# A change to a kernel

A Trainium2 kernel in raw Bass. Each change is traced through the code before it is run; then its result is given, and at the end why.

## The inputs

From the reference program:

~~~python
kernel_name = 'mk_prb_d1_jaxref_r8_0d6f52'
_drawn_inputs = setup_inputs
def setup_inputs(seed: int=0):
    np.random.seed(seed)
    _w = jnp.asarray
    def _L0_attn_setup():
        import jax, jax.numpy as jnp
        import numpy as np
        DIM_IN, DIM_K, DIM_V, N_QUERY = (128, 128, 128, 8)
        def _kaiming_uniform(key, shape):
            fan_in = shape[-2] if len(shape) > 1 else shape[-1]
            gain = 1.0 / np.sqrt(3.0)
            bound = gain * np.sqrt(3.0 / fan_in)
            return jax.random.uniform(key, shape, jnp.float32, -bound, bound)
        key = jax.random.key(seed)
        kx, kq, kk, kv, ko = jax.random.split(key, 5)
        x = jax.random.normal(kx, (4, 256, DIM_IN), dtype=jnp.float32)
        proj_q = _kaiming_uniform(kq, (N_QUERY, DIM_IN, DIM_K))
        proj_k = _kaiming_uniform(kk, (DIM_IN, DIM_K))
        proj_v = _kaiming_uniform(kv, (DIM_IN, DIM_V))
        proj_o = _kaiming_uniform(ko, (N_QUERY, DIM_IN, DIM_V))
        return {'x': x, 'proj_q': proj_q, 'proj_k': proj_k, 'proj_v': proj_v, 'proj_o': proj_o}
    _L0_attn_in = _L0_attn_setup()
    def _L0_ffn_setup():
        import jax, jax.numpy as jnp
        import numpy as np
        A, M, H = (4, 128, 128)
        E, N = (8, 512)
        key = jax.random.key(seed)
        kx, k1, k2 = jax.random.split(key, 3)
        x = jax.random.normal(kx, (A, M, H), dtype=jnp.float32)
        w1 = jax.random.normal(k1, (E, H, N), dtype=jnp.float32) * 0.02
        w2 = jax.random.normal(k2, (E, N, H), dtype=jnp.float32) * 0.02
        return {'x': x, 'w1': w1, 'w2': w2}
    _L0_ffn_in = _L0_ffn_setup()
    _d = {'L0_attn_x': _L0_attn_in['x'], 'L0_attn_proj_q': _L0_attn_in['proj_q'], 'L0_attn_proj_k': _L0_attn_in['proj_k'], 'L0_attn_proj_v': _L0_attn_in['proj_v'], 'L0_attn_proj_o': _L0_attn_in['proj_o'], 'L0_ffn_w1': _L0_ffn_in['w1'], 'L0_ffn_w2': _L0_ffn_in['w2']}
    _x0 = _d['L0_attn_x']
    _d['L0_attn_x'] = jax.random.normal(jax.random.fold_in(jax.random.key(seed), 1), (8, 1024, 128), dtype=_x0.dtype)
    del _x0
    return _d
def setup_inputs(seed=0):
    import zlib
    import numpy as np
    out = dict(_drawn_inputs(seed))
    spreads = {}
    factors = {}
    for name, (base, spread) in spreads.items():
        noise = np.random.default_rng([zlib.crc32(name.encode()), seed]).standard_normal(out[name].shape)
        drawn = base * np.exp(spread * noise) if base else spread * noise
        out[name] = jnp.asarray(drawn.astype(out[name].dtype))
    for name, factor in factors.items():
        out[name] = (out[name] * factor).astype(out[name].dtype)
    return out
~~~

## The kernel

This version passes the check below. Parts that the changes do not touch are left out, as marked.

~~~python
import math
import concourse.bass as bass
from concourse import mybir
from contextlib import ExitStack
F32, F16, U32 = mybir.dt.float32, mybir.dt.float16, mybir.dt.uint32
ALU = mybir.AluOpType
ACT = mybir.ActivationFunctionType
AX_X, AX_XY = mybir.AxisListType.X, mybir.AxisListType.XY
P = 128
EPS = 1e-5
TINY = 2.0 ** -100
EXPONENT = 0x7F800000
LOG_BOOST = math.log(16.0)
def attention_ffn(nc, x, wq, wk, wv, wo, w1, w2, out):
    B, N, D = x.shape
    H = wq.shape[0]
    E, _, M = w1.shape
    assert D == P and N == 1024 and H == 8 and M == 512
    NT = N // P
    HT = NT // 2
    TILES = B * NT
    PAIRS = B * H
    BLOCKS = 2 * PAIRS
    UNITS = 4 * BLOCKS
    PERIODS = UNITS + 8
    MC = M // P
    YW = P + 2
    BANK = 512
    SB = 5
    PR = 4
    RING = 12
    KEEP = 3 * NT
    AHEAD = NT + 1
# ... lines 34 to 36 left out
    with ctx:
        def sb(name, shape, dt):
            return ctx.enter_context(nc.sbuf_tensor(name, shape, dt))
        def pb(name, shape, dt=F32):
            return ctx.enter_context(nc.psum_tensor(name, shape, dt))
        def sem(name):
            return ctx.enter_context(nc.semaphore(name))
        xacc = sb("xacc", [P, TILES, D], F32)
        xn_hi = sb("xn_hi", [P, KEEP, D], F16)
        xn_lo = sb("xn_lo", [P, KEEP, D], F16)
# ... lines 47 to 59 left out
        f_hi = sb("f_hi", [P, D], F16)
        f_lo = sb("f_lo", [P, D], F16)
# ... lines 62 to 65 left out
        inv_scale = sb("inv_scale", [P, 3], F32)
# ... lines 67 to 69 left out
        g_hi = sb("g_hi", [P, 2, BANK], F16)
        g_lo = sb("g_lo", [P, 2, BANK], F16)
# ... lines 72 to 91 left out
        s_ps = pb("s_ps", [P, SB * BANK])
        t_ps = pb("t_ps", [P, BANK])
        turn_ps = pb("turn_ps", [P, BANK])
        misc = pb("misc", [P, BANK])
# ... lines 96 to 102 left out
        amax_ready, amax_spread, scales_a, scales, hi_ready, weights_ready = (
            sem(n) for n in ("amax_ready", "amax_spread", "scales_a", "scales", "hi_ready", "weights_ready"))
        ln_stats, ln_mean, ln_var, ln_rstd, ln_xn32, ln_hi, xn_ready = (
            sem(n) for n in ("ln_stats", "ln_mean", "ln_var", "ln_rstd", "ln_xn32", "ln_hi", "xn_ready"))
        xT_ps, xT_ready = sem("xT_ps"), sem("xT_ready")
        g_ps, g_hi_ready, g_lo_ready = sem("g_ps"), sem("g_hi_ready"), sem("g_lo_ready")
        high_done, keys_max, turned, max_found, rowed, bias_ready = (
            sem(n) for n in ("high_done", "keys_max", "turned", "max_found", "rowed", "bias_ready"))
        scores_ready, exp_done, p_hi_ready, p_lo_ready = (
            sem(n) for n in ("scores_ready", "exp_done", "p_hi_ready", "p_lo_ready"))
        pv_done, t_hi_ready, t_lo_ready = sem("pv_done"), sem("t_hi_ready"), sem("t_lo_ready")
        y_ps, y_recip, y_scaled, y_added = sem("y_ps"), sem("y_recip"), sem("y_scaled"), sem("y_added")
        ffn_ps, ffn_scaled, ffn_added = sem("ffn_ps"), sem("ffn_scaled"), sem("ffn_added")
        w1_turned, w1_evacuated, f_ps, f_copied = (
            sem(n) for n in ("w1_turned", "w1_evacuated", "f_ps", "f_copied"))
        stored = sem("stored")
        block = ctx.enter_context(nc.Block())
        def x_hi(tile, count=1):
            return xT[:, 0, (tile % KEEP) * P:(tile % KEEP + count) * P]
        def x_lo(tile, count=1):
            return xT[:, 1, (tile % KEEP) * P:(tile % KEEP + count) * P]
        def batch_tile(k):
            return (k // (2 * H)) * NT
        def query_tile(k):
            return batch_tile(k) + (k % 2) * HT
        def head(k):
            return (k // 2) % H
        def banks(u):
            return (2 * u) % SB, (2 * u + 1) % SB
        def bank(n, count=1):
            return s_ps[:, n * BANK:(n + count) * BANK]
        def parted(u):
            return banks(u)[0] == SB - 1
        def ffn_tile(n):
            pair, at = divmod(n, 8)
            if at == 1:
                tile = pair - 2 if pair < PAIRS - NT else PAIRS - NT - 2 + 2 * (pair - (PAIRS - NT))
            elif at == 5 and pair >= PAIRS - NT:
                tile = PAIRS - NT - 1 + 2 * (pair - (PAIRS - NT))
            else:
                return None
            return tile if 0 <= tile < TILES else None
        def turn_tile(n):
            pair, at = divmod(n, 8)
            return pair + NT if at == 5 and pair + NT < TILES else None
        def ln_tile(pair):
            return pair + AHEAD if 0 <= pair and pair + AHEAD < TILES else None
        @block.sync
        def _(sp):
            sp.dma_start(wkv[:, 0, :], wk).then_inc(kv_in, 16)
            sp.dma_start(wkv[:, 1, :], wv).then_inc(kv_in, 16)
            sp.dma_start(xacc[:, 0:AHEAD, :], x_tiles[:, 0:AHEAD, :]).then_inc(x_in, 16)
            sp.dma_start(w1_sb[:, :, :], w1.rearrange("e h n -> h e n")).then_inc(w1_in, 16)
            sp.dma_start(w2_sb[:, :, :, :], w2.rearrange("e (c p) d -> p e c d", p=P)).then_inc(w2_in, 16)
            sp.dma_start(xacc[:, AHEAD:TILES, :], x_tiles[:, AHEAD:TILES, :]).then_inc(x_in2, 16)
            for b in range(B):
                for half in range(2):
                    k = 2 * (b * H + H - 1) + half
                    first = query_tile(k)
                    sp.wait_ge(ffn_added, first + HT)
                    sp.wait_ge(y_added, 2 * k + 2)
                    sp.dma_start(out_tiles[:, first:first + HT, :], xacc[:, first:first + HT, :]).then_inc(stored, 16)
            sp.wait_ge(stored, 16 * 2 * B)
        @block.gpsimd
        def _(pool):
# ... lines 168 to 182 left out
            def spread_max(n):
                pool.wait_ge(amax_ready, n + 1)
                pool.partition_all_reduce(amax_all[:, n:n + 1], amax[:, n:n + 1], P, bass.bass_isa.ReduceOp.max)\
                    .then_inc(amax_spread, 1)
            spread_max(0)
            def p_low(u):
                pool.wait_ge(p_hi_ready, u + 1)
                pool.tensor_tensor(pr_lo[:, u % RING, :], pr32[:, u % PR, :], pr_hi[:, u % RING, :], ALU.subtract)\
                    .then_inc(p_lo_ready, 1)
            def add_head(k, g, ffn_adds):
                tile = query_tile(k) + 2 * g
                acc = xacc[:, tile:tile + 2, :]
                if ffn_adds >= 1:
                    pool.wait_ge(ffn_added, ffn_adds)
                if k >= 1 or g >= 1:
                    pool.wait_ge(y_added, 2 * k + g)
                pool.wait_ge(y_scaled, 2 * k + g + 1)
                pool.tensor_tensor(acc, acc, y_tmp[:, g, :, :], ALU.add).then_inc(y_added, 1)
            def add_ffn(tile, head_adds):
                acc = xacc[:, tile, :]
                pool.wait_ge(y_added, head_adds)
                pool.wait_ge(ffn_scaled, tile + 1)
                pool.tensor_tensor(acc, acc, ffn_tmp[:, :], ALU.add).then_inc(ffn_added, 1)
            head_adds = ffn_adds = 0
            for n in range(PERIODS + 2):
                k, at = divmod(n, 4)
                if 1 <= n <= UNITS:
                    p_low(n - 1)
                if n == 2:
                    spread_max(1)
                if n == 7:
                    spread_max(2)
                if at == 3 and 0 <= k - 2 < BLOCKS:
                    add_head(k - 2, 0, ffn_adds)
                    head_adds += 1
                if at == 0 and 0 <= k - 3 < BLOCKS:
                    add_head(k - 3, 1, ffn_adds)
                    head_adds += 1
                if (tile := ffn_tile(n - 1)) is not None:
                    add_ffn(tile, head_adds)
                    ffn_adds += 1
                if n % 8 == 0 and (tile := ln_tile(n // 8 - 1)) is not None:
                    pool.wait_ge(ln_var, tile - AHEAD + 2)
                    pool.tensor_tensor(rstd[:, AHEAD:AHEAD + 1], var_eps[:, AHEAD:AHEAD + 1],
                                       minus_half[:, 0:1], ALU.pow).then_inc(ln_rstd, 1)
                if n % 8 == 4 and (tile := ln_tile(n // 8 - 1)) is not None:
                    pool.wait_ge(ln_hi, tile + 1)
                    pool.tensor_tensor(xn_lo[:, tile % KEEP, 1:D], xn32[:, 0, 1:D], xn_hi[:, tile % KEEP, 1:D],
                                       ALU.subtract).then_inc(xn_ready, 1)
        @block.scalar
        def _(act):
            act.dma_start(wq_sb, wq.rearrange("h d k -> d h k")).then_inc(q_in, 16)
            act.dma_start(wo_sb, wo.rearrange("h d v -> d h v")).then_inc(o_in, 16)
            act.wait_ge(transposed, 2)
            act.activation(wqT, s_ps[:, 0:N].rearrange("p (h k) -> p h k", h=H), ACT.Copy).then_inc(evacuated, 1)
            act.wait_ge(transposed, 3)
            act.activation(woT, s_ps[:, N:2 * N], ACT.Copy).then_inc(evacuated, 1)
            act.wait_ge(folded, 2)
            act.activation(c32[:, :], s_ps[:, N:2 * N], ACT.Copy).then_inc(c_copied, 1)
            for e in range(E):
                act.wait_ge(w1_turned, e + 1)
                act.activation(w1T[:, e, :], (s_ps[:, 4 * BANK:5 * BANK], misc[:, :])[e % 2], ACT.Copy)\
                   .then_inc(w1_evacuated, 1)
                if e == 1:
                    act.wait_ge(scales, 1)
                    act.activation(a_hi[:, :, :], s_ps[:, 0:N].rearrange("p (h k) -> p h k", h=H), ACT.Copy,
                                   scale=inv_scale[:, 0:1]).then_inc(hi_ready, 1)
            def g_high(k):
                act.wait_ge(g_ps, k + 1)
                act.activation(g_hi[:, k % 2, :], misc[:, :], ACT.Copy).then_inc(g_hi_ready, 1)
            def exponentials(u):
                act.wait_ge(scores_ready, u + 1)
                if u >= PR:
                    act.wait_ge(p_lo_ready, u - PR + 1)
                if parted(u):
                    act.activation(pr32[:, u % PR, BANK:N], bank(SB - 1), ACT.Exp, bias=boost[:, 0:1], scale=scale[:, 0:1])
                    act.activation(pr32[:, u % PR, 0:BANK], bank(0), ACT.Exp, bias=boost[:, 0:1], scale=scale[:, 0:1])\
                       .then_inc(exp_done, 1)
                else:
                    act.activation(pr32[:, u % PR, :], bank(banks(u)[0], 2), ACT.Exp, bias=boost[:, 0:1],
                                   scale=scale[:, 0:1]).then_inc(exp_done, 1)
            def p_high(u):
                act.wait_ge(exp_done, u + 1)
                if u >= RING:
                    act.wait_ge(pv_done, (u - RING) // 4 + 1)
                act.activation(pr_hi[:, u % RING, :], pr32[:, u % PR, :], ACT.Copy).then_inc(p_hi_ready, 1)
            def t_high(k):
                act.wait_ge(pv_done, k + 1)
                if k >= 1:
                    act.wait_ge(y_ps, 2 * k)
                act.activation(t_hi[:, :], t_ps[:, :], ACT.Copy).then_inc(t_hi_ready, 1)
            g_high(0)
            for n in range(PERIODS):
                k, at = divmod(n, 4)
                if at == 1 and k + 1 < BLOCKS:
                    g_high(k + 1)
                if 1 <= n <= UNITS:
                    exponentials(n - 1)
                if at == 1 and 0 <= k - 2 < BLOCKS:
                    t_high(k - 2)
                if 1 <= n <= UNITS:
                    p_high(n - 1)
                if n == 4:
                    act.wait_ge(scales, 2)
                    act.activation(c_hi[:, :, 0:P], c32[:, :].rearrange("p (h k) -> p h k", h=H), ACT.Copy,
                                   scale=inv_scale[:, 1:2]).then_inc(hi_ready, 1)
        @block.tensor
        def _(pe):
            def three_pass(dst, lhs_hi, lhs_lo, rhs_hi, rhs_lo, start=True, stop=True):
                pe.matmul(dst, lhs_hi, rhs_hi, start=start, stop=False)
                pe.matmul(dst, lhs_hi, rhs_lo, start=False, stop=False)
                return pe.matmul(dst, lhs_lo, rhs_hi, start=False, stop=stop)
            pe.wait_ge(consts, 7)
            pe.wait_ge(kv_in, 32)
            for n in range(2):
                last = pe.matmul(t_ps[:, n * P:(n + 1) * P], wkv[:, n, :], centre[:, :], start=True, stop=True)
            last.then_inc(transposed, 1)
            pe.wait_ge(q_in, 16)
            for h in range(H):
                last = pe.matmul(s_ps[:, h * P:(h + 1) * P], wq_sb[:, h, :], centre[:, :], start=True, stop=True)
            last.then_inc(transposed, 1)
            pe.wait_ge(o_in, 16)
            for h in range(H):
                last = pe.matmul(s_ps[:, N + h * P:N + (h + 1) * P], wo_sb[:, h, :], ident[:, :], start=True, stop=True)
            last.then_inc(transposed, 1)
            pe.wait_ge(kv_ready, 1)
            pe.wait_ge(evacuated, 1)
            for h in range(H):
                last = pe.matmul(s_ps[:, h * P:(h + 1) * P], wqT[:, h, :], wkvT[:, 0:P], start=True, stop=True)
            last.then_inc(folded, 1)
            pe.wait_ge(evacuated, 2)
            for n in range(2):
                last = pe.matmul(s_ps[:, N + n * BANK:N + (n + 1) * BANK], wkvT[:, P:2 * P],
                                 woT[:, n * BANK:(n + 1) * BANK], start=True, stop=True)
            last.then_inc(folded, 1)
            pe.wait_ge(w1_in, 16)
            for e in range(E):
                if e >= 2:
                    pe.wait_ge(w1_evacuated, e - 1)
                for c in range(MC):
                    dst = (s_ps[:, 4 * BANK + c * P:4 * BANK + (c + 1) * P], misc[:, c * P:(c + 1) * P])[e % 2]
                    last = pe.matmul(dst, w1_sb[:, e, c * P:(c + 1) * P], centre[:, :], start=True, stop=True)
                last.then_inc(w1_turned, 1)
            for t in range(NT):
                pe.wait_ge(xn_ready, t + 1)
                if t == HT:
                    pe.wait_ge(xT_ready, HT)
                at = (t % HT) * 2 * P
                pe.transpose(turn16[:, at:at + P], xn_hi[:, t, :], ident16[:, :])
                last = pe.transpose(turn16[:, at + P:at + 2 * P], xn_lo[:, t, :], ident16[:, :])
                if t % HT == HT - 1:
                    last.then_inc(xT_ps, 1)
            def project(k):
                tile = query_tile(k)
                pe.wait_ge(xT_ready, tile + HT)
                three_pass(misc[:, :], a_hi[:, head(k), :], a_lo[:, head(k), :], x_hi(tile, HT), x_lo(tile, HT))\
                    .then_inc(g_ps, 1)
            def high_pass(u):
                k, j = divmod(u, 4)
                if j == 0:
                    pe.wait_ge(g_hi_ready, k + 1)
                    pe.wait_ge(xT_ready, batch_tile(k) + NT)
                queries = g_hi[:, k % 2, j * P:(j + 1) * P]
                for n, at in enumerate(banks(u)):
                    if u - 3 + n >= 0:
                        pe.wait_ge(exp_done, u - 3 + n + 1)
                    keys = batch_tile(k) + (0 if at == min(banks(u)) else HT)
                    for i in range(HT):
                        last = pe.matmul(s_ps[:, at * BANK + i * P:at * BANK + (i + 1) * P], x_hi(keys + i), queries,
                                         start=i == 0, stop=False, skip_group_check=True)
                last.then_inc(high_done, 1)
            def low_passes(u):
                k, j = divmod(u, 4)
                if j == 0:
                    pe.wait_ge(g_lo_ready, k + 1)
                pe.wait_ge(bias_ready, u + 1)
                q_hi, q_lo = g_hi[:, k % 2, j * P:(j + 1) * P], g_lo[:, k % 2, j * P:(j + 1) * P]
                for at in banks(u):
                    keys = batch_tile(k) + (0 if at == min(banks(u)) else HT)
                    for i in range(HT):
                        dst = s_ps[:, at * BANK + i * P:at * BANK + (i + 1) * P]
                        pe.matmul(dst, x_hi(keys + i), q_lo, start=False, stop=False, skip_group_check=True)
                        last = pe.matmul(dst, x_lo(keys + i), q_hi, start=False, stop=True, skip_group_check=True)
                last.then_inc(scores_ready, 1)
            def turn_keys_max(u):
                pe.wait_ge(keys_max, u + 1)
                if u >= 1:
                    pe.wait_ge(bias_ready, u)
                if parted(u):
                    pe.transpose(turn16[:, P:2 * P], key_max[:, u % 2, 1, :], ident16[:, :])
                pe.transpose(turn16[:, 0:P], key_max[:, u % 2, 0, :], ident16[:, :]).then_inc(turned, 1)
            def max_to_row(u):
                pe.wait_ge(max_found, u + 1)
                pe.matmul(turn_ps[:, 2 * P:3 * P], minus_max[:, u % 2, :], ident16[:, :], start=True, stop=True)\
                  .then_inc(rowed, 1)
            def weigh(k, t):
                if t == 0:
                    pe.wait_ge(p_lo_ready, 4 * k + 4)
                    if k == 0:
                        pe.wait_ge(f_copied, 1)
                    else:
                        pe.wait_ge(t_lo_ready, k)
                tile = (batch_tile(k) + t) % KEEP
                at = (4 * k) % RING
                p_hi, p_lo = pr_hi[:, at:at + 4, t * P:(t + 1) * P], pr_lo[:, at:at + 4, t * P:(t + 1) * P]
                done = three_pass(t_ps[:, :].rearrange("p (j c) -> p j c", j=4), xn_hi[:, tile, :], xn_lo[:, tile, :],
                                  p_hi, p_lo, start=t == 0, stop=t == NT - 1)
                if t == NT - 1:
                    done.then_inc(pv_done, 1)
            def fold_ffn(e):
                if e == 0:
                    pe.wait_ge(w2_in, 16)
                    pe.wait_ge(w1_evacuated, E)
                for c in range(MC):
                    last = pe.matmul(t_ps[:, 0:D], w1T[:, e, c * P:(c + 1) * P], w2_sb[:, e, c, :],
                                     start=e == 0 and c == 0, stop=e == E - 1 and c == MC - 1)
                if e == E - 1:
                    last.then_inc(f_ps, 1)
            def chunk(s):
                if 2 <= s < 2 + E:
                    fold_ffn(s - 2)
                k, i = divmod(s - 12, 8)
                if 0 <= k < BLOCKS:
                    if i < 6:
                        weigh(k, i)
                    if i == 6:
                        weigh(k, 6)
                        weigh(k, 7)
            def head_out(k, g):
                c_h, c_l = c_hi[:, head(k), :], c_lo[:, head(k), :]
                for q in range(2):
                    cols = slice((2 * g + q) * P, (2 * g + q + 1) * P)
                    last = three_pass(misc[:, q * 256:q * 256 + YW], t_hi[:, cols], t_lo[:, cols], c_h, c_l)
                last.then_inc(y_ps, 1)
            def work_on_misc(n):
                k, at = divmod(n, 4)
                if at == 0 and k + 1 < BLOCKS:
                    if k >= 3:
                        pe.wait_ge(y_scaled, 2 * (k - 3) + 2)
                    else:
                        pe.wait_ge(g_lo_ready, k + 1)
                    project(k + 1)
                if at == 1:
                    if k + 1 < BLOCKS:
                        pe.wait_ge(g_lo_ready, k + 2)
                    if (tile := ffn_tile(n)) is not None:
                        pe.wait_ge(weights_ready, 3)
                        three_pass(misc[:, 0:D], x_hi(tile), x_lo(tile), f_hi[:, :], f_lo[:, :]).then_inc(ffn_ps, 1)
                    if (tile := turn_tile(n)) is not None:
                        pe.wait_ge(xn_ready, tile + 1)
                        pe.transpose(misc16[:, 0:P], xn_hi[:, tile % KEEP, :], ident16[:, :])
                        pe.transpose(misc16[:, P:2 * P], xn_lo[:, tile % KEEP, :], ident16[:, :]).then_inc(xT_ps, 1)
                if at == 2 and 0 <= k - 2 < BLOCKS:
                    if (tile := ffn_tile(n - 1)) is not None:
                        pe.wait_ge(ffn_scaled, tile + 1)
                    if (tile := turn_tile(n - 1)) is not None:
                        pe.wait_ge(xT_ready, tile + 1)
                    if k == 2:
                        pe.wait_ge(weights_ready, 2)
                    pe.wait_ge(t_lo_ready, k - 1)
                    head_out(k - 2, 0)
                if at == 3 and 0 <= k - 2 < BLOCKS:
                    pe.wait_ge(y_scaled, 2 * (k - 2) + 1)
                    head_out(k - 2, 1)
            pe.wait_ge(weights_ready, 1)
            pe.wait_ge(w1_evacuated, E)
            project(0)
            for n in range(PERIODS):
                if n < UNITS:
                    high_pass(n)
                if 1 <= n <= UNITS:
                    low_passes(n - 1)
                chunk(2 * n)
                if n < UNITS:
                    turn_keys_max(n)
                chunk(2 * n + 1)
                if n < UNITS:
                    max_to_row(n)
                work_on_misc(n)
        @block.vector
        def _(dve):
            dve.memset(xn_hi[:, :, 0:1], 1.0).then_inc(slot_set, 1)
            dve.memset(xn_lo[:, :, 0:1], 0.0).then_inc(slot_set, 1)
            dve.memset(boost[:, :], LOG_BOOST).then_inc(slot_set, 1)
            dve.memset(c_hi[:, :, P:YW], 0.0).then_inc(slot_set, 1)
# ... lines 468 to 471 left out
            def tile_mean(slot):
                dve.bn_aggr(mean_var[:, slot, :], stats[:, slot, :]).then_inc(ln_mean, 1)
            def normalise(tile, slot, row):
                dve.tensor_scalar(xn32[:, row, 1:D], xacc[:, tile, 1:D], mean_var[:, slot, 0:1],
                                  rstd[:, slot:slot + 1], ALU.subtract, ALU.mult).then_inc(ln_xn32, 1)
            def split_high(tile, tiles, count):
                dve.wait_ge(ln_xn32, count)
                at = tile % KEEP
                dve.tensor_copy(xn_hi[:, at:at + tiles, 1:D], xn32[:, 0:tiles, 1:D]).then_inc(ln_hi, tiles)
            def find_amax(n, source):
                dve.tensor_reduce(amax[:, n:n + 1], source, AX_X, ALU.max, apply_absolute_value=True)\
                   .then_inc(amax_ready, 1)
            def power_of_two(n):
                dve.wait_ge(amax_spread, n + 1)
                dve.tensor_scalar_max(amax_floor[:, n:n + 1], amax_all[:, n:n + 1], TINY).then_inc(scales_a, 1)
                dve.wait_ge(scales_a, 2 * n + 1)
                dve.tensor_scalar(scale[:, n:n + 1].bitcast(U32), amax_floor[:, n:n + 1].bitcast(U32), EXPONENT, None,
                                  ALU.bitwise_and).then_inc(scales_a, 1)
                dve.wait_ge(scales_a, 2 * n + 2)
                dve.reciprocal(inv_scale[:, n:n + 1], scale[:, n:n + 1]).then_inc(scales, 1)
                dve.wait_ge(scales, n + 1)
            dve.wait_ge(transposed, 1)
            dve.tensor_copy(wkvT[:, :], t_ps[:, 0:2 * P]).then_inc(kv_ready, 1)
            dve.wait_ge(x_in, 16)
            for t in range(AHEAD):
# ... lines 497 to 510 left out
            dve.tensor_tensor(xn_lo[:, 0:AHEAD, 1:D], xn32[:, 0:AHEAD, 1:D], xn_hi[:, 0:AHEAD, 1:D], ALU.subtract)\
               .then_inc(xn_ready, AHEAD)
            dve.wait_ge(hi_ready, 1)
            dve.scalar_tensor_tensor(out=a_lo[:, :, :], in0=s_ps[:, 0:N].rearrange("p (h k) -> p h k", h=H),
                                     scalar=inv_scale[:, 0:1], in1=a_hi[:, :, :],
                                     op0=ALU.mult, op1=ALU.subtract).then_inc(weights_ready, 1)
            for n in range(2):
                dve.wait_ge(xT_ps, n + 1)
                dve.tensor_copy(xT[:, :, n * BANK:(n + 1) * BANK].rearrange("p k (t c) -> p k t c", c=P),
                                turn16.rearrange("p (t k c) -> p k t c", k=2, c=P)).then_inc(xT_ready, HT)
            def g_low(k):
                dve.wait_ge(g_hi_ready, k + 1)
                dve.tensor_tensor(g_lo[:, k % 2, :], misc[:, :], g_hi[:, k % 2, :], ALU.subtract).then_inc(g_lo_ready, 1)
            def max_of_keys(u):
                dve.wait_ge(high_done, u + 1)
                if parted(u):
                    dve.tensor_reduce(key_max[:, u % 2, 1, :], bank(SB - 1).rearrange("p (t q) -> p q t", q=P), AX_X, ALU.max)
                    dve.tensor_reduce(key_max[:, u % 2, 0, :], bank(0).rearrange("p (t q) -> p q t", q=P), AX_X, ALU.max)\
                       .then_inc(keys_max, 1)
                else:
                    dve.tensor_reduce(key_max[:, u % 2, 0, :], bank(banks(u)[0], 2).rearrange("p (t q) -> p q t", q=P),
                                      AX_X, ALU.max).then_inc(keys_max, 1)
            def find_max(u):
                dve.wait_ge(turned, u + 1)
                width = 2 * P if parted(u) else P
                dve.tensor_reduce(minus_max[:, u % 2, 0:1], turn16[:, 0:width], AX_X, ALU.max, negate=True)\
                   .then_inc(max_found, 1)
            def place_bias(u):
                k, j = divmod(u, 4)
                dve.wait_ge(rowed, u + 1)
                if j == 0:
                    dve.wait_ge(g_lo_ready, k + 1)
                dve.tensor_copy(g_lo[0:1, k % 2, j * P:(j + 1) * P], turn_ps[0:1, 2 * P:3 * P]).then_inc(bias_ready, 1)
            def t_low(k):
                dve.wait_ge(t_hi_ready, k + 1)
                dve.tensor_tensor(t_lo[:, :], t_ps[:, :], t_hi[:, :], ALU.subtract).then_inc(t_lo_ready, 1)
            def scale_head(k, g):
                count = 2 * k + g + 1
                y = misc[:, :].rearrange("p (q c) -> p q c", c=256)
                dve.wait_ge(y_ps, count)
                dve.reciprocal(recip[:, :], y[:, :, P]).then_inc(y_recip, 1)
                if count > 2:
                    dve.wait_ge(y_added, count - 2)
                dve.wait_ge(y_recip, count)
                dve.scalar_tensor_tensor(out=y_tmp[:, g, :, :], in0=y[:, :, 0:D], scalar=scale[:, 1:2],
                                         in1=recip[:, :].unsqueeze(2).to_broadcast([P, 2, D]),
                                         op0=ALU.mult, op1=ALU.mult).then_inc(y_scaled, 1)
            def scale_ffn(tile):
                dve.wait_ge(ffn_ps, tile + 1)
                if tile >= 1:
                    dve.wait_ge(ffn_added, tile)
                dve.tensor_scalar(ffn_tmp[:, :], misc[:, 0:D], scale[:, 2:3], None, ALU.mult).then_inc(ffn_scaled, 1)
            def copy_turned(tile):
                at = (tile % KEEP) * P
                dve.wait_ge(xT_ps, tile - NT + 3)
                dve.tensor_copy(xT[:, :, at:at + P], misc16[:, 0:2 * P].rearrange("p (k c) -> p k c", k=2))\
                   .then_inc(xT_ready, 1)
            def early_work(n):
                pair, at = divmod(n, 8)
                if n % 4 == 1 and n // 4 + 1 < BLOCKS:
                    g_low(n // 4 + 1)
                if at == 4 and (tile := ln_tile(pair)) is not None:
                    if pair == 0:
                        dve.wait_ge(x_in2, 16)
                    dve.bn_stats(stats[:, AHEAD, :], xacc[:, tile, :]).then_inc(ln_stats, 1)
                if at == 6 and (tile := ln_tile(pair)) is not None:
                    dve.wait_ge(ln_stats, tile + 1)
                    tile_mean(AHEAD)
                if at == 7 and (tile := ln_tile(pair)) is not None:
                    dve.wait_ge(ln_mean, tile + 1)
                    dve.tensor_scalar_add(var_eps[:, AHEAD:AHEAD + 1], mean_var[:, AHEAD, 1:2], EPS).then_inc(ln_var, 1)
                if at == 2 and (tile := ln_tile(pair - 1)) is not None:
                    dve.wait_ge(ln_rstd, tile + 1)
                    dve.wait_ge(xn_ready, tile)
                    normalise(tile, AHEAD, 0)
                if at == 3 and (tile := ln_tile(pair - 1)) is not None:
                    split_high(tile, 1, tile + 1)
                if n == 3:
                    power_of_two(1)
                if n == 5:
                    dve.wait_ge(f_ps, 1)
                    dve.tensor_copy(f32w[:, :], t_ps[:, 0:D]).then_inc(f_copied, 1)
                if n == 8:
                    power_of_two(2)
                    dve.tensor_scalar(f_hi[:, :], f32w[:, :], inv_scale[:, 2:3], None, ALU.mult).then_inc(hi_ready, 1)
                if n == 11:
                    dve.wait_ge(hi_ready, 3)
                    dve.scalar_tensor_tensor(out=f_lo[:, :], in0=f32w[:, :], scalar=inv_scale[:, 2:3], in1=f_hi[:, :],
                                             op0=ALU.mult, op1=ALU.subtract).then_inc(weights_ready, 1)
            def late_work(n):
                k, at = divmod(n, 4)
                if at == 1 and 0 <= k - 2 < BLOCKS:
                    t_low(k - 2)
                if (tile := ffn_tile(n)) is not None:
                    scale_ffn(tile)
                if (tile := turn_tile(n)) is not None:
                    copy_turned(tile)
                if at == 2 and 0 <= k - 2 < BLOCKS:
                    scale_head(k - 2, 0)
                if at == 3 and 0 <= k - 2 < BLOCKS:
                    scale_head(k - 2, 1)
                if n == 1:
                    dve.wait_ge(c_copied, 1)
                    find_amax(1, c32[:, :])
                if n == 6:
                    dve.wait_ge(f_copied, 1)
                    find_amax(2, f32w[:, :])
                if n == 5:
                    dve.wait_ge(hi_ready, 2)
                    dve.scalar_tensor_tensor(out=c_lo[:, :, 0:P], in0=c32[:, :].rearrange("p (h k) -> p h k", h=H),
                                             scalar=inv_scale[:, 1:2], in1=c_hi[:, :, 0:P],
                                             op0=ALU.mult, op1=ALU.subtract).then_inc(weights_ready, 1)
            g_low(0)
            for n in range(PERIODS):
                if n < UNITS:
                    max_of_keys(n)
                early_work(n)
                if n < UNITS:
                    find_max(n)
                    place_bias(n)
                late_work(n)
_INS = ['L0_attn_x', 'L0_attn_proj_q', 'L0_attn_proj_k', 'L0_attn_proj_v', 'L0_attn_proj_o', 'L0_ffn_w1', 'L0_ffn_w2']
def kernel(**inputs):
    import numpy as _np
    import concourse.bacc as _bacc
    from concourse import mybir as _mybir
    from concourse.bass_utils import run_bass_kernel_spmd as _run
    nc = _bacc.Bacc("TRN2", target_bir_lowering=False, num_devices=1)
    arrays, args = {}, []
    for name in _INS:
        a = _np.ascontiguousarray(inputs[name])
        arrays[f"in_{name}_dram"] = a
        args.append(nc.dram_tensor(f"in_{name}_dram", a.shape, _mybir.dt.from_np(a.dtype), kind="ExternalInput").ap())
    shape = inputs['L0_attn_x'].shape
    args.append(nc.dram_tensor("out_0_dram", shape, _mybir.dt.float32, kind="ExternalOutput").ap())
    attention_ffn(nc, *args)
    r = _run(nc, [arrays], core_ids=[0])
    return r.results[0]["out_0_dram"]
~~~

## The check

Each version is built for the chip and then run in the instruction-level simulator with its race detector on. The run must end, and the outputs must be finite and agree with the reference within bounds. A version can fail by a data race, a semaphore race, a deadlock, NaN or inf, wrong values, a read of memory that it has not written, or a refusal by the build. The simulator fills memory that was never written with NaN and refuses most reads of bytes that still belong to an earlier tile. The race detector takes semaphore waits and drains, with what follows from them, as order. Queue order serves between TensorE's matmuls and transposes, except in the row-tile case below; on another engine it does not order a compute instruction's write after an earlier compute instruction's read, whatever the distance. It also counts as data races, when nothing orders them, two engines on one PSUM bank and 32-partition quadrant, reads included; two matmuls from different row tiles of one tiling mode into one bank and quadrant; and two Pool instructions in which different Q7 cores both read or both write the same 16 partitions, the cores being counted from each operand's start partition. A wait on an engine's compute instruction covers its earlier compute instructions. Most reads of SBUF or PSUM bytes last written under another tensor's name are refused, padding included.

## Change 1, to the kernel above

~~~diff
--- before.py
+++ after.py
@@ -22,7 +22,7 @@
     PAIRS = B * H
     BLOCKS = 2 * PAIRS
     UNITS = 4 * BLOCKS
-    PERIODS = UNITS + 8
+    PERIODS = UNITS + 9
     MC = M // P
     YW = P + 2
     BANK = 512
@@ -206,16 +206,14 @@
             head_adds = ffn_adds = 0
             for n in range(PERIODS + 2):
                 k, at = divmod(n, 4)
-                if 1 <= n <= UNITS:
-                    p_low(n - 1)
                 if n == 2:
                     spread_max(1)
                 if n == 7:
                     spread_max(2)
-                if at == 3 and 0 <= k - 2 < BLOCKS:
-                    add_head(k - 2, 0, ffn_adds)
+                if at == 0 and 0 <= k - 3 < BLOCKS:
+                    add_head(k - 3, 0, ffn_adds)
                     head_adds += 1
-                if at == 0 and 0 <= k - 3 < BLOCKS:
+                if at == 1 and 0 <= k - 3 < BLOCKS:
                     add_head(k - 3, 1, ffn_adds)
                     head_adds += 1
                 if (tile := ffn_tile(n - 1)) is not None:
@@ -229,6 +227,8 @@
                     pool.wait_ge(ln_hi, tile + 1)
                     pool.tensor_tensor(xn_lo[:, tile % KEEP, 1:D], xn32[:, 0, 1:D], xn_hi[:, tile % KEEP, 1:D],
                                        ALU.subtract).then_inc(xn_ready, 1)
+                if 1 <= n <= UNITS:
+                    p_low(n - 1)
         @block.scalar
         def _(act):
             act.dma_start(wq_sb, wq.rearrange("h d k -> d h k")).then_inc(q_in, 16)
@@ -274,12 +274,12 @@
             g_high(0)
             for n in range(PERIODS):
                 k, at = divmod(n, 4)
-                if at == 1 and k + 1 < BLOCKS:
-                    g_high(k + 1)
+                if at == 1 and 0 <= k - 2 < BLOCKS:
+                    t_high(k - 2)
                 if 1 <= n <= UNITS:
                     exponentials(n - 1)
-                if at == 1 and 0 <= k - 2 < BLOCKS:
-                    t_high(k - 2)
+                if at == 2 and k + 1 < BLOCKS:
+                    g_high(k + 1)
                 if 1 <= n <= UNITS:
                     p_high(n - 1)
                 if n == 4:
@@ -337,33 +337,36 @@
                 pe.wait_ge(xT_ready, tile + HT)
                 three_pass(misc[:, :], a_hi[:, head(k), :], a_lo[:, head(k), :], x_hi(tile, HT), x_lo(tile, HT))\
                     .then_inc(g_ps, 1)
-            def high_pass(u):
+            def high_pass(u, half):
                 k, j = divmod(u, 4)
-                if j == 0:
+                if j == 0 and half == 0:
                     pe.wait_ge(g_hi_ready, k + 1)
                     pe.wait_ge(xT_ready, batch_tile(k) + NT)
-                queries = g_hi[:, k % 2, j * P:(j + 1) * P]
-                for n, at in enumerate(banks(u)):
-                    if u - 3 + n >= 0:
-                        pe.wait_ge(exp_done, u - 3 + n + 1)
-                    keys = batch_tile(k) + (0 if at == min(banks(u)) else HT)
-                    for i in range(HT):
-                        last = pe.matmul(s_ps[:, at * BANK + i * P:at * BANK + (i + 1) * P], x_hi(keys + i), queries,
-                                         start=i == 0, stop=False, skip_group_check=True)
-                last.then_inc(high_done, 1)
-            def low_passes(u):
+                if u - 3 + half >= 0:
+                    pe.wait_ge(exp_done, u - 3 + half + 1)
+                at = banks(u)[half]
+                keys = batch_tile(k) + (0 if at == min(banks(u)) else HT)
+                for i in range(HT):
+                    last = pe.matmul(s_ps[:, at * BANK + i * P:at * BANK + (i + 1) * P], x_hi(keys + i),
+                                     g_hi[:, k % 2, j * P:(j + 1) * P], start=i == 0, stop=False, skip_group_check=True)
+                if half == 1:
+                    last.then_inc(high_done, 1)
+            def low_passes(u, half):
                 k, j = divmod(u, 4)
-                if j == 0:
-                    pe.wait_ge(g_lo_ready, k + 1)
-                pe.wait_ge(bias_ready, u + 1)
-                q_hi, q_lo = g_hi[:, k % 2, j * P:(j + 1) * P], g_lo[:, k % 2, j * P:(j + 1) * P]
-                for at in banks(u):
-                    keys = batch_tile(k) + (0 if at == min(banks(u)) else HT)
-                    for i in range(HT):
-                        dst = s_ps[:, at * BANK + i * P:at * BANK + (i + 1) * P]
-                        pe.matmul(dst, x_hi(keys + i), q_lo, start=False, stop=False, skip_group_check=True)
-                        last = pe.matmul(dst, x_lo(keys + i), q_hi, start=False, stop=True, skip_group_check=True)
-                last.then_inc(scores_ready, 1)
+                if half == 0:
+                    pe.wait_ge(bias_ready, u + 1)
+                    if j == 0:
+                        pe.wait_ge(g_lo_ready, k + 1)
+                at = banks(u)[half]
+                keys = batch_tile(k) + (0 if at == min(banks(u)) else HT)
+                for i in range(HT):
+                    dst = s_ps[:, at * BANK + i * P:at * BANK + (i + 1) * P]
+                    pe.matmul(dst, x_hi(keys + i), g_lo[:, k % 2, j * P:(j + 1) * P],
+                              start=False, stop=False, skip_group_check=True)
+                    last = pe.matmul(dst, x_lo(keys + i), g_hi[:, k % 2, j * P:(j + 1) * P],
+                                     start=False, stop=True, skip_group_check=True)
+                if half == 1:
+                    last.then_inc(scores_ready, 1)
             def turn_keys_max(u):
                 pe.wait_ge(keys_max, u + 1)
                 if u >= 1:
@@ -375,20 +378,24 @@
                 pe.wait_ge(max_found, u + 1)
                 pe.matmul(turn_ps[:, 2 * P:3 * P], minus_max[:, u % 2, :], ident16[:, :], start=True, stop=True)\
                   .then_inc(rowed, 1)
-            def weigh(k, t):
-                if t == 0:
-                    pe.wait_ge(p_lo_ready, 4 * k + 4)
-                    if k == 0:
-                        pe.wait_ge(f_copied, 1)
-                    else:
-                        pe.wait_ge(t_lo_ready, k)
+            def weigh(k, t, first, rest):
                 tile = (batch_tile(k) + t) % KEEP
                 at = (4 * k) % RING
                 p_hi, p_lo = pr_hi[:, at:at + 4, t * P:(t + 1) * P], pr_lo[:, at:at + 4, t * P:(t + 1) * P]
-                done = three_pass(t_ps[:, :].rearrange("p (j c) -> p j c", j=4), xn_hi[:, tile, :], xn_lo[:, tile, :],
-                                  p_hi, p_lo, start=t == 0, stop=t == NT - 1)
-                if t == NT - 1:
-                    done.then_inc(pv_done, 1)
+                dst = t_ps[:, :].rearrange("p (j c) -> p j c", j=4)
+                if first:
+                    if t == 0:
+                        pe.wait_ge(p_lo_ready, 4 * k + 4)
+                        if k == 0:
+                            pe.wait_ge(f_copied, 1)
+                        else:
+                            pe.wait_ge(t_lo_ready, k)
+                    pe.matmul(dst, xn_hi[:, tile, :], p_hi, start=t == 0, stop=False)
+                if rest:
+                    pe.matmul(dst, xn_hi[:, tile, :], p_lo, start=False, stop=False)
+                    done = pe.matmul(dst, xn_lo[:, tile, :], p_hi, start=False, stop=t == NT - 1)
+                    if t == NT - 1:
+                        done.then_inc(pv_done, 1)
             def fold_ffn(e):
                 if e == 0:
                     pe.wait_ge(w2_in, 16)
@@ -398,16 +405,12 @@
                                      start=e == 0 and c == 0, stop=e == E - 1 and c == MC - 1)
                 if e == E - 1:
                     last.then_inc(f_ps, 1)
-            def chunk(s):
-                if 2 <= s < 2 + E:
+            def chunk(s, first=True, rest=True):
+                if 2 <= s < 2 + E and rest:
                     fold_ffn(s - 2)
-                k, i = divmod(s - 12, 8)
+                k, t = divmod(s - 12, NT)
                 if 0 <= k < BLOCKS:
-                    if i < 6:
-                        weigh(k, i)
-                    if i == 6:
-                        weigh(k, 6)
-                        weigh(k, 7)
+                    weigh(k, t, first, rest)
             def head_out(k, g):
                 c_h, c_l = c_hi[:, head(k), :], c_lo[:, head(k), :]
                 for q in range(2):
@@ -416,48 +419,64 @@
                 last.then_inc(y_ps, 1)
             def work_on_misc(n):
                 k, at = divmod(n, 4)
-                if at == 0 and k + 1 < BLOCKS:
-                    if k >= 3:
+                if at == 1:
+                    if 0 <= k - 3 < BLOCKS:
                         pe.wait_ge(y_scaled, 2 * (k - 3) + 2)
-                    else:
-                        pe.wait_ge(g_lo_ready, k + 1)
-                    project(k + 1)
-                if at == 1:
-                    if k + 1 < BLOCKS:
-                        pe.wait_ge(g_lo_ready, k + 2)
                     if (tile := ffn_tile(n)) is not None:
                         pe.wait_ge(weights_ready, 3)
                         three_pass(misc[:, 0:D], x_hi(tile), x_lo(tile), f_hi[:, :], f_lo[:, :]).then_inc(ffn_ps, 1)
                     if (tile := turn_tile(n)) is not None:
+                        if k < 3:
+                            pe.wait_ge(g_lo_ready, k + 1)
                         pe.wait_ge(xn_ready, tile + 1)
                         pe.transpose(misc16[:, 0:P], xn_hi[:, tile % KEEP, :], ident16[:, :])
                         pe.transpose(misc16[:, P:2 * P], xn_lo[:, tile % KEEP, :], ident16[:, :]).then_inc(xT_ps, 1)
-                if at == 2 and 0 <= k - 2 < BLOCKS:
+                if at == 2 and k + 1 < BLOCKS:
                     if (tile := ffn_tile(n - 1)) is not None:
                         pe.wait_ge(ffn_scaled, tile + 1)
                     if (tile := turn_tile(n - 1)) is not None:
                         pe.wait_ge(xT_ready, tile + 1)
+                    pe.wait_ge(g_lo_ready, k + 1)
+                    project(k + 1)
+                if at == 3 and 0 <= k - 2 < BLOCKS:
+                    if k + 1 < BLOCKS:
+                        pe.wait_ge(g_lo_ready, k + 2)
+                    elif (tile := ffn_tile(n - 2)) is not None:
+                        pe.wait_ge(ffn_scaled, tile + 1)
                     if k == 2:
                         pe.wait_ge(weights_ready, 2)
                     pe.wait_ge(t_lo_ready, k - 1)
                     head_out(k - 2, 0)
-                if at == 3 and 0 <= k - 2 < BLOCKS:
-                    pe.wait_ge(y_scaled, 2 * (k - 2) + 1)
-                    head_out(k - 2, 1)
+                if at == 0 and 0 <= k - 3 < BLOCKS:
+                    pe.wait_ge(y_scaled, 2 * (k - 3) + 1)
+                    head_out(k - 3, 1)
             pe.wait_ge(weights_ready, 1)
             pe.wait_ge(w1_evacuated, E)
             project(0)
             for n in range(PERIODS):
                 if n < UNITS:
-                    high_pass(n)
+                    high_pass(n, 0)
                 if 1 <= n <= UNITS:
-                    low_passes(n - 1)
+                    max_to_row(n - 1)
+                if n < UNITS:
+                    high_pass(n, 1)
                 chunk(2 * n)
-                if n < UNITS:
-                    turn_keys_max(n)
-                chunk(2 * n + 1)
-                if n < UNITS:
-                    max_to_row(n)
+                if n % 4 == 1:
+                    chunk(2 * n + 1)
+                    if 1 <= n <= UNITS:
+                        low_passes(n - 1, 0)
+                    if n < UNITS:
+                        turn_keys_max(n)
+                    if 1 <= n <= UNITS:
+                        low_passes(n - 1, 1)
+                else:
+                    if 1 <= n <= UNITS:
+                        low_passes(n - 1, 0)
+                        low_passes(n - 1, 1)
+                    chunk(2 * n + 1, rest=False)
+                    if n < UNITS:
+                        turn_keys_max(n)
+                    chunk(2 * n + 1, first=False)
                 work_on_misc(n)
         @block.vector
         def _(dve):
@@ -565,10 +584,36 @@
                 dve.wait_ge(xT_ps, tile - NT + 3)
                 dve.tensor_copy(xT[:, :, at:at + P], misc16[:, 0:2 * P].rearrange("p (k c) -> p k c", k=2))\
                    .then_inc(xT_ready, 1)
-            def early_work(n):
+            def between_maxima(n):
                 pair, at = divmod(n, 8)
-                if n % 4 == 1 and n // 4 + 1 < BLOCKS:
-                    g_low(n // 4 + 1)
+                k = n // 4
+                if (tile := ffn_tile(n - 1)) is not None:
+                    scale_ffn(tile)
+                if (tile := turn_tile(n - 1)) is not None:
+                    copy_turned(tile)
+                if n % 4 == 3 and k + 1 < BLOCKS:
+                    g_low(k + 1)
+                if n % 4 == 0 and 0 <= k - 3 < BLOCKS:
+                    scale_head(k - 3, 0)
+                if n % 4 == 1 and 0 <= k - 3 < BLOCKS:
+                    scale_head(k - 3, 1)
+                if n == 3:
+                    power_of_two(1)
+                if n == 5:
+                    dve.wait_ge(f_ps, 1)
+                    dve.tensor_copy(f32w[:, :], t_ps[:, 0:D]).then_inc(f_copied, 1)
+                if n == 8:
+                    power_of_two(2)
+                    dve.tensor_scalar(f_hi[:, :], f32w[:, :], inv_scale[:, 2:3], None, ALU.mult).then_inc(hi_ready, 1)
+                if n == 11:
+                    dve.wait_ge(hi_ready, 3)
+                    dve.scalar_tensor_tensor(out=f_lo[:, :], in0=f32w[:, :], scalar=inv_scale[:, 2:3], in1=f_hi[:, :],
+                                             op0=ALU.mult, op1=ALU.subtract).then_inc(weights_ready, 1)
+            def before_bias(n):
+                pair, at = divmod(n, 8)
+                k = n // 4
+                if n % 4 == 1 and 0 <= k - 2 < BLOCKS:
+                    t_low(k - 2)
                 if at == 4 and (tile := ln_tile(pair)) is not None:
                     if pair == 0:
                         dve.wait_ge(x_in2, 16)
@@ -585,30 +630,6 @@
                     normalise(tile, AHEAD, 0)
                 if at == 3 and (tile := ln_tile(pair - 1)) is not None:
                     split_high(tile, 1, tile + 1)
-                if n == 3:
-                    power_of_two(1)
-                if n == 5:
-                    dve.wait_ge(f_ps, 1)
-                    dve.tensor_copy(f32w[:, :], t_ps[:, 0:D]).then_inc(f_copied, 1)
-                if n == 8:
-                    power_of_two(2)
-                    dve.tensor_scalar(f_hi[:, :], f32w[:, :], inv_scale[:, 2:3], None, ALU.mult).then_inc(hi_ready, 1)
-                if n == 11:
-                    dve.wait_ge(hi_ready, 3)
-                    dve.scalar_tensor_tensor(out=f_lo[:, :], in0=f32w[:, :], scalar=inv_scale[:, 2:3], in1=f_hi[:, :],
-                                             op0=ALU.mult, op1=ALU.subtract).then_inc(weights_ready, 1)
-            def late_work(n):
-                k, at = divmod(n, 4)
-                if at == 1 and 0 <= k - 2 < BLOCKS:
-                    t_low(k - 2)
-                if (tile := ffn_tile(n)) is not None:
-                    scale_ffn(tile)
-                if (tile := turn_tile(n)) is not None:
-                    copy_turned(tile)
-                if at == 2 and 0 <= k - 2 < BLOCKS:
-                    scale_head(k - 2, 0)
-                if at == 3 and 0 <= k - 2 < BLOCKS:
-                    scale_head(k - 2, 1)
                 if n == 1:
                     dve.wait_ge(c_copied, 1)
                     find_amax(1, c32[:, :])
@@ -621,14 +642,15 @@
                                              scalar=inv_scale[:, 1:2], in1=c_hi[:, :, 0:P],
                                              op0=ALU.mult, op1=ALU.subtract).then_inc(weights_ready, 1)
             g_low(0)
-            for n in range(PERIODS):
+            for n in range(PERIODS + 2):
+                if 1 <= n <= UNITS:
+                    place_bias(n - 1)
                 if n < UNITS:
                     max_of_keys(n)
-                early_work(n)
+                between_maxima(n)
                 if n < UNITS:
                     find_max(n)
-                    place_bias(n)
-                late_work(n)
+                before_bias(n)
 _INS = ['L0_attn_x', 'L0_attn_proj_q', 'L0_attn_proj_k', 'L0_attn_proj_v', 'L0_attn_proj_o', 'L0_ffn_w1', 'L0_ffn_w2']
 def kernel(**inputs):
     import numpy as _np
~~~

### Trace

Step 1. The diff, in order.
- PERIODS becomes 4*128+9 = 521.
- Pool: `p_low` moves to the period's end; `add_head` moves to at 0 and at 1 (k-3).
- ACT: `t_high` goes before `exponentials`; `g_high(k+1)` moves from at 1 to at 2.
- PE: `high_pass` and `low_passes` split by bank; `weigh` split into first/rest; `chunk` becomes one tile per chunk; misc work is re-timed (ffn/turn at 1, project at 2, head_out at 3 and 0); `max_to_row(n-1)` moves into the next period.
- DVE: `between_maxima` and `before_bias` replace early/late work; `place_bias(n-1)` opens the next period; the loop runs to 522.

Step 2. Do the trip counts cover everything? B=8, BLOCKS=128, UNITS=512. The last PE period is 520 = 4*130, at 0, giving `head_out(127, 1)`. DVE `scale_head(127, 1)` and Pool `add_head(127, 1)` fall at 521, inside their 0..522. The last `weigh` has s = 12+8*127+7 = 1035, period 517; ACT `t_high(127)` and DVE `t_low(127)` are also at 517. The last ffn tile, 63, is at n=485. The count of y_added reaches 256, which sync awaits for k=127.

Step 3. Does each chunk run once? In periods with n%4==1, `chunk(2 * n + 1)` runs whole. Otherwise it runs with `rest=False`, then `first=False`. The fold runs only where rest is true, so s=2..9 gives e=0..7 once each, and f_ps comes in period 4. `weigh` opens t_ps at t=0, an even chunk that runs whole; t=1..7 never set start. The transposes between the halves go to turn_ps, another bank, so they leave t_ps's bits alone. Old tile 7 shared chunk i=6; now i=7 serves it.

Step 4. Score banks. Unit u half 0 uses bank 2u%5, last held by unit u-3's second bank; the wait is exp_done u-2. Half 1's bank was unit u-2's first; the wait is exp_done u-1. At u=3, half 0 is bank 1 (unit 0, exp_done 1), half 1 is bank 2 (unit 1, exp_done 2). Banks of n-1 and n are disjoint mod 5, so low passes on n-1 do not meet DVE's maximum over n. Could start clear a live group? Only i=0 has start, ahead of its bank's other matmuls, and low passes come a period later. The Trainium skill's PSUM page says a start clears the whole bank's bits in the written quadrants; each bank here has one unit at a time.

Step 5. turn_ps. Period n: `max_to_row(n-1)` waits max_found n, after find_max read turn16. `place_bias(n-1)` waits rowed n. `turn_keys_max(n)` waits keys_max n+1 and bias_ready n, so DVE has read the row. minus_max slot u%2: find_max(u) waits turned u+1, issued after max_to_row(u-2). A TensorE increment covers its earlier matmuls, since these complete in program order. key_max's slot is covered by the high_done wait.

Step 6. g_hi and g_lo. `g_high(k+1)` at ACT 4k+2 follows scores_ready 4k+2, past the old slot's last reader, unit 4k-1. Old `g_low(k-1)` is covered because project(k+1) waited g_lo_ready k+1. `g_low(k+1)` at DVE 4k+3 follows high_done 4k+4, issued after low_passes(4k+1). First bias into the new slot: u=4k+4, DVE 4k+5, with `dve.wait_ge(g_lo_ready, k + 1)` in its own k closing that write-after-write. `high_pass` at 4k+4 waits for g_hi.

Step 7. misc, the bank with most hazards. Cycle for block k:
- PE 4k, head_out(k-3,1): waits y_scaled 2(k-3)+1, made at DVE 4k.
- PE 4k+1: waits y_scaled 2(k-3)+2, then ffn or turn.
- PE 4k+2: waits ffn_scaled / xT_ready, and g_lo_ready k+1, then project.
- PE 4k+3: waits g_lo_ready k+2, which covers ACT's g_high read too, then head_out(k-2,0).
First trips: project(1) at 2 waits g_lo_ready 1. Turn of tile 8 at 5 waits g_lo_ready 2 by the new `if k < 3`. Project(2) at 6 waits xT_ready 9. At 13, k=3, y_scaled 2 stands. ffn begins at 17. For k=127, no project occurs, and ffn_tile(509) would be 69, hence None; head_out(125,0) follows the y_scaled wait at 509.

Step 8. The removed waits: `g_lo_ready, k + 2` at at 1 is gone, since project is now at 2; it reappears at 3. The `y_scaled` wait before project moved to at 1. Nothing is left uncovered. recip's rewrite is ordered too: scale_head waits y_ps, whose head_out came after the prior y_scaled wait.

Step 9. t_ps, t_hi, t_lo. pv_done k-1 is made at PE 4k+1 ahead of low_passes(4k), while ACT's t_high(k-2) now precedes exponentials(4k). Is that a cycle? No: nothing that PE issues ahead of that pv_done waits for ACT's `t_high(k-2)` or `exponentials(4k)`. `t_high(k-2)` also waits y_ps 2(k-2), from head_out(k-3,1) at PE 4k, already issued. t_low(k-2) at DVE 4k+1 gives t_lo_ready k-1, awaited by weigh(k-1,0) at PE 4k+2. weigh(0,0) at 6 waits f_copied, given at DVE 5.

Step 10. Other cycles. PE n half 1 needs exp(n-2), ACT n-1, which needs low(n-2), PE n-1. PE at 3 waits g_low(k+1), DVE 4k+3 before find_max; it needs ACT g_high at 4k+2, placed before that period's p_high and needing project at PE 4k+2. PE at 0, 1 and 2 wait on DVE's between_maxima of the same period, whose own inputs are issued earlier. Pool at 4k waits y_scaled from DVE 4k; exponentials need p_lo only four units back. weigh(k,0) at 4k+6 wants p_low(4k+3) from Pool 4k+4. No ring of waits closes.

Step 11. Start-up. find_amax(1) DVE 1, spread_max(1) Pool 2 after p_low(0), power_of_two(1) DVE 3, c_hi ACT 4, c_lo DVE 5, used PE 11. f32w DVE 5, amax 2 at DVE 6, spread at Pool 7, f_hi DVE 8, f_lo DVE 11, used PE 17. p_low(0) needs bias_ready 1, posted at DVE 1's start. hi_ready counts 1, 2 (ACT) then 3 (DVE, after waiting 2): ordered.

Step 12. Layer norm and adds. Tile 9: ln_var DVE 7, rstd Pool 8, normalise DVE 10, split 11, xn_lo Pool 12, turned at PE 13 with xn_ready 10, copied at DVE 14. For a batch's last tile 8b+7: turned PE 64b-3, copied DVE 64b-2, used PE 64b. y_tmp slot g waits y_added count-2. Pool's xacc adds are ordered by y_added and ffn_added with counts taken at issue. pr32 and the 12-slot ring keep their p_lo_ready and pv_done waits. DVE's per-tile scratch reuse lies behind its own later waits (ln_stats, ln_mean).

Step 13. The left-out lines are initial set-up the diff does not touch. No fault was found. The riskiest new access is project and head_out sharing misc in their new order, closed by `pe.wait_ge(y_scaled, 2 * (k - 3) + 2)` and `pe.wait_ge(g_lo_ready, k + 2)`; next is t_high ahead of exponentials, where nothing that PE issues ahead of pv_done k-1 waits for exponentials(4k). The forecast is a pass.

Verdict before the run: it passes the check (chance of passing: 90 in 100).

### Result

The version passed the check. It also gave the right result on a Trainium2 chip.

## Why change 1 passed

A near version failed with a data race:

~~~text
PsumBankConflict: PSUM bank conflict (core 0): PE WRITE(misc) and the earlier DVE READ(misc) both use PSUM bank 7, partitions 0-31, and nothing orders them: the earlier instruction is DVE instruction #116 and engine PE is only synchronized with DVE instructions through #114.
[cut]
~~~

From that version to this one:

~~~diff
--- before.py
+++ after.py
@@ -421,11 +421,11 @@
                 k, at = divmod(n, 4)
                 if at == 1:
-                    if 0 <= k - 4 < BLOCKS:
-                        pe.wait_ge(y_scaled, 2 * (k - 4) + 2)
+                    if 0 <= k - 3 < BLOCKS:
+                        pe.wait_ge(y_scaled, 2 * (k - 3) + 2)
                     if (tile := ffn_tile(n)) is not None:
                         pe.wait_ge(weights_ready, 3)
                         three_pass(misc[:, 0:D], x_hi(tile), x_lo(tile), f_hi[:, :], f_lo[:, :]).then_inc(ffn_ps, 1)
                     if (tile := turn_tile(n)) is not None:
-                        if k < 4:
+                        if k < 3:
                             pe.wait_ge(g_lo_ready, k + 1)
                         pe.wait_ge(xn_ready, tile + 1)
~~~

The sensitive place is `misc` in period 4k+1. At 4k `head_out(k - 3, 1)` fills it, and in DVE period 4k+1 `scale_head(k - 3, 1)` reads it through `dve.reciprocal` and `scalar_tensor_tensor`. In PE period 4k+1 a turn or FFN product overwrites it. The line that orders them is `pe.wait_ge(y_scaled, 2 * (k - 3) + 2)`.

At n = 13, k = 3, this waits for `y_scaled` 2. The near version tests `0 <= k - 4` and so waits for no `y_scaled` there. Its `if k < 4` wait, `g_lo_ready` 4, comes from DVE period 11. `xn_ready` 10 depends on nothing as late as the read. The newest DVE event that PE has seen is `keys_max` 14, from `max_of_keys(13)`, just ahead of the two reads of `scale_head(0, 1)`.

That fits "only synchronized with DVE instructions through #114" against a read at #116. The pair is likely the transpose of tile 9 and a read of `scale_head(0, 1)`; the message names only PE, DVE and `misc`. The message supplies the deciding rule, and the Trainium skill's PSUM page agrees: different engines need an order on one bank and quadrant. This version also ran correctly on the chip; the near version on a chip is not run.

The trace in hindsight. Step 7 decided it: it walked `misc` through 4k to 4k+3 and fixed "At 13, k=3, y_scaled 2 stands", exactly what the near version lacks. Step 8 accounted for the moved `y_scaled` wait, and step 13 named that line as the closing one. Recounts agree: last PE period 520, last `weigh` at s = 1035 in period 517, tile 63 at n = 485, tile 9 turned at 13. The pass settles the doubt about rings of waits in steps 9 and 10. Step 13 sets the left-out set-up lines aside as untouched by the diff; the pass shows no fault there.

To carry over. When work sharing a PSUM bank is moved between pipeline periods, list the bank's writers and readers in the new order and check that each overwrite waits for a count that covers the read immediately before it, starting at the first trip where both occur. A count from one block earlier leaves that read unordered.
